# A change to a kernel

A Trainium2 kernel in raw Bass for eight cores. Each change is traced through the code before it is run; then its result is given, and at the end why.

## The inputs

From the reference program:

~~~python
kernel_name = 'mk_macaron_d2_jaxref_r8_b60e42'
~~~

The reference program's inputs, by name, type and shape, before any split over the cores:

~~~text
L0_attn_x: float32 [16, 256, 128]
L0_attn_w_qkv: float32 [6, 128, 384]
L0_attn_w_out: float32 [6, 128, 128]
L0_attn_b_out: float32 [6, 128]
L0_attn_gamma: float32 [6, 128]
L0_attn_beta: float32 [6, 128]
L0_ffn_gate_w: float32 [8, 128]
L0_ffn_w_gate: float32 [8, 64, 128]
L0_ffn_w_up: float32 [8, 64, 128]
L0_ffn_w_down: float32 [8, 128, 64]
L1_attn_W_in: float32 [128, 512]
L1_attn_conv_k: float32 [4, 1, 256]
L1_attn_conv_b: float32 [256]
L1_attn_W_xproj: float32 [256, 48]
L1_attn_W_dt: float32 [16, 256]
L1_attn_b_dt: float32 [256]
L1_attn_A_log: float32 [256, 16]
L1_attn_D: float32 [256]
L1_attn_W_out: float32 [256, 128]
L1_ffn_wqkv: float32 [2, 128, 1536]
L1_ffn_q_scale: float32 [2, 64]
L1_ffn_k_scale: float32 [2, 64]
L1_ffn_wo: float32 [2, 512, 128]
L1_ffn_ln_g: float32 [2, 128]
L1_ffn_ln_b: float32 [2, 128]
L1_ffn_w1: float32 [2, 128, 682]
L1_ffn_b1: float32 [2, 682]
L1_ffn_w2: float32 [2, 341, 128]
L1_ffn_b2: float32 [2, 128]
~~~

## The kernel

This version passes the check below. Parts that the changes do not touch are left out, as marked.

~~~python
from contextlib import ExitStack
import numpy as np
import concourse.bass as bass
from concourse import mybir
FP32 = mybir.dt.float32
BF16 = mybir.dt.bfloat16
ALU = mybir.AluOpType
ACT = mybir.ActivationFunctionType
AX = mybir.AxisListType
P = 128
CORES = 8
BATCH, SEQ_LEN, DIM = 16, 256, 128
SEQS = BATCH // CORES
# ... lines 14 to 32 left out
    def sem(self, name):
        kind = name.split("_")[0]
        if kind not in self.sems:
            self.sems[kind], self.sem_stacks[kind] = {}, self.stack.enter_context(ExitStack())
        if name not in self.sems[kind]:
            self.sems[kind][name] = self.sem_stacks[kind].enter_context(self.nc.semaphore(name))
        return self.sems[kind][name]
# ... lines 40 to 74 left out
def place(k):
    nc = k.nc
    k.psum = k.stack.enter_context(nc.psum_tensor("psum", [P, 8, 512], FP32))
# ... lines 78 to 85 left out
    k.rot_cos = k.sbuf("rot_cos", [P, layers * (SEQ_LEN // P), 2, HEAD_DIM])
    k.rot_sin = k.sbuf("rot_sin", [P, layers * (SEQ_LEN // P), 2, HEAD_DIM])
# ... lines 88 to 90 left out
    k.ident, k.loc_wa, k.loc_wf = k.const["ident"], k.const["loc_wa"], k.const["loc_wf"]
# ... lines 92 to 108 left out
def prepare_tables(k, pool, piece, pieces):
# ... lines 110 to 112 left out
    if piece < layers:
        for tab, const, by in ((k.rot_cos, "loc_cos", "loc_scale"), (k.rot_sin, "loc_sin", "loc_scale_swapped")):
            nc.gpsimd.tensor_tensor(tab[:, T * piece:T * (piece + 1)], k.const[const],
                                    k.const[by][:, piece:piece + 1].broadcast_to([P, T, 2, HEAD_DIM]), ALU.mult)
    if piece == 1:
        nc.gpsimd.tensor_copy(k.loc_mask[:], k.const["loc_mask"])
        nc.gpsimd.tensor_copy(k.loc_ident[:], k.ident)
        pool.wait_ge(k.pack_loaded["ssm"], 16)
    if piece >= layers:
        size = 2 * SSM_STATE // (pieces - layers)
        rows = slice((piece - layers) * size, (piece - layers + 1) * size)
        nc.gpsimd.tensor_copy(k.ssm_pick[:, rows, :], k.const["ssm_pick"][:, rows].unsqueeze(2).broadcast_to([P, size, P]))
def keep_warm(k, pe, out, times):
    for _ in range(times):
        k.nc.tensor.matmul(out[:, 0:P], k.ident[:], k.ident[:], start=True, stop=True)
# ... lines 128 to 143 left out
        last = k.nc.vector.bn_stats(b.stats[:, j, :], tile(j))
# ... lines 145 to 148 left out
        last = k.nc.vector.bn_aggr(b.mv[:, j, :], b.stats[:, j, :])
# ... lines 150 to 155 left out
def norm_apply(k, dve, b, t, out, tile, done):
    dve.wait_ge(b.rstd_ready, t + 1)
    for j in range(b.tiles):
        last = k.nc.vector.tensor_scalar(out(j), tile(j), b.mv[:, j, 0:1], b.rstd[:, j:j + 1],
                                         ALU.subtract, ALU.mult)
    last.then_inc(*done)
def moe_stage(k, name, opening=False, follow=None):
    nc, psum, x = k.nc, k.psum, k.x
# ... lines 164 to 167 left out
    W = GT * P
    C = MOE_CHUNKS
    with ExitStack() as mem:
        def sb(n, shape, dtype=FP32):
            return k.sbuf(f"{name}_{n}", shape, dtype, mem)
# ... lines 173 to 190 left out
        hid = sb("hid", [P, 2, W])
# ... lines 192 to 210 left out
        def bank(u): return psum[:, 3 + u, 0:W]
        def onehot_bank(u): return psum[0:EXPERTS, 3 + u, W:2 * W]
        def gate_ps(s): return psum[:, 5 + s, 0:W]
        def up_ps(s): return psum[:, 5 + s, W:2 * W]
        MASK = psum[:, 7, 0:W]
        def tiles(ap, t):
            return ap[:, bass.ts(t, GT), :]
        def transpose_h(pe, t, u):
            pe.wait_ge(h_ready, t + 1)
            for j in range(GT):
                last = nc.tensor.transpose(bank(u)[:, j * P:(j + 1) * P], h[:, u, j, :], k.ident[:])
# ... lines 222 to 228 left out
        def transpose_scaled(pe, t, u):
            pe.wait_ge(hs_ready, t + 1)
            for j in range(GT):
                nc.tensor.transpose(bank(u)[:, j * P:(j + 1) * P], hs[:, u, j, :], k.ident[:])
            for j in range(GT):
                last = nc.tensor.transpose(onehot_bank(u)[:, j * P:(j + 1) * P],
                                           onehot[:, u, j, :], k.ident[:])
# ... lines 236 to 246 left out
        def down(pe, t, u, c):
            pe.wait_ge(hid_ready, C * t + c + 1)
            for j in range(GT):
                last = nc.tensor.matmul(bank(u)[:, j * P:(j + 1) * P], hid[:, c % 2, j * P:(j + 1) * P],
# ... lines 251 to 264 left out
        def normalize(dve, t, u):
            dve.wait_ge(rstd_ready, t + 1)
            for j in range(GT):
                last = nc.vector.tensor_scalar(h[:, u, j, :], x[:, bass.ts(GT * t + j, 1), :], mv[:, u, j, 0:1],
                                               rstd[:, u, j:j + 1], ALU.subtract, ALU.mult)
            last.then_inc(h_ready, 1)
        def choose(dve, t, u):
# ... lines 272 to 275 left out
            nc.vector.tensor_tensor(is_top[:, u], logits,
                                    top[:, u, :].unsqueeze(2).broadcast_to([P, GT, EXPERTS]),
                                    ALU.is_equal).then_inc(front[u], 1)
            dve.wait_ge(front[u], 3)
            nc.vector.tensor_tensor(ranked[:, u], is_top[:, u], rank[:], ALU.mult).then_inc(front[u], 1)
# ... lines 281 to 283 left out
            nc.vector.tensor_tensor(onehot[:, u], ranked[:, u],
                                    first[:, u, :].unsqueeze(2).broadcast_to([P, GT, EXPERTS]), ALU.is_equal)
            dve.wait_ge(tanh_ready, t + 1)
            nc.vector.tensor_scalar(rw[:, u, :], tanh[:, u, :], 0.5, 0.5, ALU.mult, ALU.add).then_inc(front[u], 1)
            dve.wait_ge(front[u], 6)
            for j in range(GT):
                last = nc.vector.tensor_scalar(hs[:, u, j, :], h[:, u, j, :], rw[:, u, j:j + 1], None, ALU.mult)
            last.then_inc(hs_ready, 1)
        def hidden(dve, t, u, c):
            s = c % 2
            dve.wait_ge(silu_ready, C * t + c + 1)
            nc.vector.tensor_tensor(su[:, s, :], silu[:, s, :], up_ps(s), ALU.mult).then_inc(su_ready, 1)
            dve.wait_ge(su_ready, C * t + c + 1)
            dve.wait_ge(mask_in_psum, C * t + c + 1)
            nc.vector.tensor_tensor(hid[:, s, :], su[:, s, :], MASK, ALU.mult).then_inc(hid_ready, 1)
        def add_result(dve, t, u):
            dve.wait_ge(out_ready, t + 1)
            nc.vector.scalar_tensor_tensor(tiles(x, t), bank(u).rearrange("p (j f) -> p j f", f=DIM), 0.5,
                                           tiles(x, t), ALU.mult, ALU.add).then_inc(x_done, 1)
        def copy_hT(act, t, u):
            act.wait_ge(hT_in_psum, t + 1)
            nc.scalar.activation(hT[:, u, :], bank(u), ACT.Copy).then_inc(hT_ready, 1)
# ... lines 306 to 308 left out
        def copy_hsT(act, t, u):
            act.wait_ge(hsT_in_psum, t + 1)
            nc.scalar.activation(hsT[:, u, :], bank(u), ACT.Copy)
            nc.scalar.activation(maskT[:, u, :], onehot_bank(u), ACT.Copy).then_inc(hsT_ready, 1)
# ... lines 313 to 409 left out
def linear_attention_stage(k, name="lin"):
    nc, psum, x, y = k.nc, k.psum, k.x, k.y
# ... lines 412 to 414 left out
    with ExitStack() as mem:
        def sb(n, shape):
            return k.sbuf(f"{name}_{n}", shape, FP32, mem)
# ... lines 418 to 430 left out
        def sem(n):
            return k.sem(f"{name}_{n}")
# ... lines 433 to 444 left out
        def part(s, bank, at, n): return psum[:, 4 * s + bank, at:at + n]
# ... lines 446 to 452 left out
        def unit(l, s): return SEQS * l + s
# ... lines 454 to 457 left out
        def transpose_h(pe, l, s):
            pe.wait_ge(h_ready, unit(l, s) + 1)
            for j in range(T):
                last = nc.tensor.transpose(hT_ps(s)[:, tile(j)], h[:, s, j, :], k.ident[:])
# ... lines 462 to 501 left out
        def inverse_q(dve, l, s):
            dve.wait_ge(exp_q_ready, unit(l, s) + 1)
            nc.vector.reciprocal(inv_q[:, s, :], sum_q[:, s, :]).then_inc(inv_q_ready, 1)
        def inverse_k(dve, l, s):
            dve.wait_ge(exp_k_ready, unit(l, s) + 1)
            nc.vector.reciprocal(inv_k[:, s, :], sum_k[:, s, :]).then_inc(inv_k_ready, 1)
        def scale_WO(dve, l, s):
            dve.wait_ge(inv_q_ready, unit(l, s) + 1)
            nc.vector.tensor_scalar(WO[:, s, :], W_out(l), inv_q[:, s, :], None, ALU.mult).then_inc(WO_ready, 1)
        def scale_q(dve, l, s):
            dve.wait_ge(qo_in_psum, unit(l, s) + 1)
            dve.wait_ge(inv_k_ready, unit(l, s) + 1)
            for j in range(T):
                last = nc.vector.tensor_scalar(qo[:, s, j, :], qo_ps(s)[:, tile(j)], inv_k[:, s, j:j + 1], None, ALU.mult)
# ... lines 516 to 535 left out
        def copy_vT(act, l, s):
            act.wait_ge(v_in_psum, unit(l, s) + 1)
            nc.scalar.activation(vT[:, s, :], v_ps(s), ACT.Copy).then_inc(vT_ready, 1)
        def copy_G(act, l, s):
            act.wait_ge(G_in_psum, unit(l, s) + 1)
            nc.scalar.activation(G[:, s, :], G_ps(s), ACT.Copy).then_inc(G_ready, 1)
        def add_bias(pool, l, s):
            settle(pool, h_ready, unit(l, s) + 1)
            rows = y[:, rows_of(s), :]
            nc.gpsimd.tensor_tensor(rows, rows, bias[:, l:l + 1, :].broadcast_to([P, T, DIM]), ALU.add).then_inc(bias_added, 1)
# ... lines 546 to 624 left out
def state_space(k, name, mem):
    nc, psum, x = k.nc, k.psum, k.x
    GT = SEQ_LEN // P
    GROUPS = TILES // GT
    W = GT * P
    GS = W // SEQ_LEN
    C = SSM_INNER // P
# ... lines 632 to 639 left out
    def sb(n, shape, dtype=FP32):
        return k.sbuf(f"{name}_{n}", shape, dtype, mem)
# ... lines 642 to 690 left out
    FA, FB = psum[:, 0, 0:W], psum[:, 1, 0:W]
    def b_bank(n): return psum[:, 4 + n % 2, 0:W]
    C_BANK = psum[:, 6, 0:W]
    DRIVE_BANK = psum[:, 2, 0:C * W].rearrange("p (c w) -> p c w", c=C)
    WARM_BANK = psum[:, 3, :]
# ... lines 696 to 698 left out
    def y_bank(c): return psum[:, 7, c * W:(c + 1) * W]
# ... lines 700 to 702 left out
    def pe_front(pe, n, t, u):
        if n == 3:
            pe.wait_ge(h_ready, t + 1)
            for j in range(GT):
                last = nc.tensor.transpose(FB[:, j * P:(j + 1) * P], h[:, j, :], k.ident[:])
# ... lines 708 to 744 left out
    def accumulate(pe, t, n, before):
# ... lines 746 to 748 left out
        for c in range(C):
            last = nc.tensor.matmul(y_bank(c), k.ident[:], read[:, n % DEPTH, c, :],
# ... lines 751 to 781 left out
    def dve_front(dve, n, t, u):
# ... lines 783 to 788 left out
        if 5 <= n < 5 + SSM_TAPS:
# ... lines 790 to 792 left out
            for c in range(C):
                src = padded[:, c, :, tap:tap + SEQ_LEN]
                if tap == 0:
                    nc.vector.tensor_scalar(conv[:, c], src, taps[:, c, 0:1], conv_b[:, c:c + 1],
                                            ALU.mult, ALU.add).then_inc(conv_steps, 1)
                else:
                    dve.wait_ge(conv_steps, C * SSM_TAPS * t + C * (tap - 1) + c + 1)
                    nc.vector.scalar_tensor_tensor(conv[:, c], src, taps[:, c, tap:tap + 1], conv[:, c],
                                                   ALU.mult, ALU.add).then_inc(conv_steps, 1)
# ... lines 802 to 811 left out
        if n == 13:
# ... lines 813 to 815 left out
            nc.vector.tensor_tensor(dtu[:, u], dt[:, u], u_act[:, u], ALU.mult).then_inc(dtu_ready, 1)
    def dve_gate(dve, t, u):
        dve.wait_ge(y_added, DEPTH + N * (t + 1))
        for c in range(C):
            last = nc.vector.scalar_tensor_tensor(gated[:, c, :], u_act[:, u, c, :], skip[:, c:c + 1],
                                                  y_bank(c), ALU.mult, ALU.add)
        last.then_inc(y_left, 1)
    def pool_gate(pool, t, u):
        settle(pool, y_left, t + 1)
        nc.gpsimd.tensor_tensor(gated[:], gated[:], z_act[:, u], ALU.mult).then_inc(gated_ready, 1)
# ... lines 826 to 829 left out
    def dve_drive(dve, t, u, n):
# ... lines 831 to 835 left out
        nc.vector.tensor_tensor(drive_of(t, n), dtu[:, u],
                                psum[:, 4 + n % 2:5 + n % 2, 0:W].broadcast_to([P, C, W]), ALU.mult).then_inc(drive_ready, 1)
    def dve_scan(dve, t, n):
# ... lines 839 to 842 left out
        nc.vector.tensor_tensor_scan(state[:, n % DEPTH].rearrange("p c w -> p (c w)"),
                                     decay[:, n % DEPTH].rearrange("p s l -> p (s l)"),
                                     drive_of(t, n).rearrange("p c w -> p (c w)"), 0.0, ALU.mult, ALU.add)\
# ... lines 846 to 863 left out
    def act_front(act, n, t, u):
        if n == 4:
            act.wait_ge(hT_in_psum, t + 1)
            nc.scalar.activation(hT[:], FB, ACT.Copy).then_inc(hT_ready, 1)
        if n == 5:
            act.wait_ge(padding_zero, 1)
            act.wait_ge(xin_in_psum, t + 1)
            for c, bank in enumerate((FA, FB)):
                last = nc.scalar.activation(padded[:, c, :, PAD:PAD + SEQ_LEN],
                                            bank.rearrange("p (q l) -> p q l", l=SEQ_LEN), ACT.Copy)
# ... lines 874 to 880 left out
        if n == 10:
            act.wait_ge(xdbl_in_psum, t + 1)
            nc.scalar.activation(dt_low[:], FA[0:SSM_RANK, :], ACT.Copy)
            nc.scalar.activation(bc[0:64, u, :], FA[0:64, :], ACT.Copy).then_inc(low_ready, 1)
# ... lines 885 to 903 left out
    def act_work(act, t, u, nxt, prev, follow):
        for n in range(N):
            act.wait_ge(c_in_psum, N * t + n + 1)
            act.wait_ge(read_ready, N * t + n + 1)
            nc.scalar.activation(c_row[:, n % DEPTH, :], C_BANK, ACT.Copy).then_inc(c_ready, 1)
# ... lines 909 to 918 left out
    def pool_work(pool, t, u, nxt, prev, follow):
        for n in range(N):
# ... lines 921 to 924 left out
            nc.gpsimd.tensor_tensor(read[:, s], state[:, s],
                                    c_row[:, s:s + 1, :].broadcast_to([P, C, W]), ALU.mult).then_inc(read_ready, 1)
# ... lines 927 to 934 left out
    def prepare_dve(dve):
        nc.vector.memset(padded[:], 0.0).then_inc(padding_zero, 1)
        dve.wait_ge(A_exp_ready, 1)
        nc.vector.tensor_scalar(A[:], A[:], -1.0, None, ALU.mult).then_inc(A_ready, 1)
# ... lines 939 to 941 left out
    def main(follow):
        nonlocal decay, drive, state, c_row, read, gated
        with ExitStack() as work:
            def sb(n, shape):
                return k.sbuf(f"{name}_{n}", shape, FP32, work)
# ... lines 947 to 999 left out
HEADS, HEAD_DIM, WINDOW = 8, 64, 64
INNER = HEADS * HEAD_DIM
# ... lines 1002 to 1004 left out
def local_attention(k, name, mem):
    nc, psum, x, y = k.nc, k.psum, k.x, k.y
    T = SEQ_LEN // P
    LAYERS = k.shapes["loc_wa"][1]
    HP = HEADS // 2
    HALF = HP // 2
    STEPS = 4
    QK = 2 * INNER
    C = HID_CHUNKS
# ... lines 1014 to 1021 left out
    def sb(n, shape, dtype=FP32):
        return k.sbuf(f"{name}_{n}", shape, dtype, mem)
# ... lines 1024 to 1031 left out
    v = sb("v", [P, SEQS, T, INNER])
    v_mid = sb("v_mid", [P, SEQS, INNER])
    outer = [NormBuffers(k, f"{name}_outer{s}", f"loc_outer{s}", T, mem) for s in range(SEQS)]
    def sem(n):
        return k.sem(f"loc_{n}")
    edge_zero, x_done = sem("edge_zero"), sem("x_done")
    y_for_attn, y_for_ffn = sem("y_for_attn"), sem("y_for_ffn")
    hT_in_psum, hT_ready = sem("hT_in_psum"), sem("hT_ready")
    v_in_psum, v_ready = sem("v_in_psum"), sem("v_ready")
    def q_and_k(what):
        return sem(f"q_{what}"), sem(f"k_{what}")
    qk_in_psum, square_ready, by_sin_ready = q_and_k("in_psum"), q_and_k("square_ready"), q_and_k("by_sin_ready")
    ss_ready, inv_norm_ready = q_and_k("ss_ready"), q_and_k("inv_norm_ready")
    sum_ready, rot_ready = q_and_k("sum_ready"), q_and_k("rot_ready")
# ... lines 1046 to 1052 stand in the diff
    fhT_in_psum, fhT_ready = sem("fhT_in_psum"), sem("fhT_ready")
    up_done, gelu_ready, hid_ready = sem("up_done"), sem("gelu_ready"), sem("hid_ready")
    ffn_in_psum, bias_added = sem("ffn_in_psum"), sem("bias_added")
    HT = psum[:, 3, 0:SEQ_LEN]
    def qk_bank(j, b): return psum[:, 2 * j + b, :]
    def v_bank(j): return psum[:, j, :]
# ... lines 1059 to 1064 stand in the diff
    def a_ps(s, c): return f_half(s, (2, 3, 1)[c], 0)
    def g_ps(s, c): return f_half(s, (2, 3, 1)[c], 1)
    def unit(l, s): return SEQS * l + s
    def rows_of(s): return slice(T * s, T * (s + 1))
    def after(eng, sem, value):
        if value > 0:
            eng.wait_ge(sem, value)
    def transpose_rows(pe, l, s):
        pe.wait_ge(y_for_attn, unit(l, s) + 1)
        for b in range(2):
            after(pe, qkT_ready[b], T * unit(l, s))
        for j in range(T):
            last = nc.tensor.transpose(HT[:, j * P:(j + 1) * P], y[:, T * s + j, :], k.ident[:])
        last.then_inc(hT_in_psum, 1)
# ... lines 1079 to 1086 left out
    def transpose_qk(pe, l, s, j, b):
# ... lines 1088 to 1093 left out
        for c in range(HP):
            last = nc.tensor.transpose(qkT_bank(j, b)[:, c * P:(c + 1) * P],
                                       qk[:, j, b * INNER + c * P:b * INNER + (c + 1) * P], k.ident[:])
        last.then_inc(qkT_in_psum[b], 1)
    def scores(pe, l, s, half):
        n = unit(l, s)
        if half == 0:
# ... lines 1101 to 1104 left out
            after(pe, oT_ready, 2 * n - 1)
            after(pe, y_for_ffn, n)
        else:
            after(pe, oT_ready, 2 * n)
            after(pe, prob_T_ready, STEPS * n)
        for e in range(2):
            nc.tensor.matmul(score_bank(2 * half + e), ident_bf[:], mask[:], start=True, stop=False, skip_group_check=True)
        W = WINDOW
        blocks = ((slice(0, P), slice(0, P), 0, slice(0, P)),
                  (slice(0, P), slice(P, P + W), 1, slice(P, P + W)),
                  (slice(0, W), slice(P + W, 2 * P), 1, slice(W, P)),
                  (slice(W, P), slice(P + W, 2 * P), 1, slice(P + W, 2 * P)))
        for c in range(HALF):
            for rows, cols, j, keys in blocks:
                for e in range(2):
                    d = slice(HEAD_DIM * e, HEAD_DIM * (e + 1))
                    last = nc.tensor.matmul(score_bank(2 * half + e)[rows, 2 * c * P + cols.start:2 * c * P + cols.stop],
                                            qT[d, s, HALF * half + c, j * P + rows.start:j * P + rows.stop],
                                            kT[d, s, HALF * half + c, keys],
# ... lines 1124 to 1130 stand in the diff
    def weighted(pe, l, s, half):
        n = unit(l, s)
        pe.wait_ge(v_ready, T * (n + 1))
        pe.wait_ge(prob_T_ready, STEPS * n + 2 * half + 2)
        for c in range(HALF):
            for cols, values in ((slice(0, P), v[:, s, 0]), (slice(P, P + WINDOW), v_mid[:, s]),
                                 (slice(P + WINDOW, 2 * P), v[:, s, 1])):
                for e in range(2):
                    head = 2 * (HALF * half + c) + e
                    last = nc.tensor.matmul(
                        o_bank(half)[HEAD_DIM * e:HEAD_DIM * (e + 1), c * SEQ_LEN + cols.start:c * SEQ_LEN + cols.stop],
# ... lines 1142 to 1147 stand in the diff
            for c in range(HP):
                last = nc.tensor.matmul(ATTN[:, j * P:(j + 1) * P], oT[:, c, j * P:(j + 1) * P], w_o(l)[:, c, :],
                                        start=(c == 0), stop=(c == HP - 1))
        last.then_inc(attn_in_psum, 1)
    def shift_rows(pe, l, s):
        pe.wait_ge(y_for_ffn, unit(l, s) + 1)
        if s == 0:
            for b in range(2):
                pe.wait_ge(qkT_ready[b], T * (unit(l, 1) + 1))
        nc.tensor.matmul(shifted_ps(s), shift[:], y[:, rows_of(s), DIM // 2:DIM], start=True, stop=False,
                         skip_group_check=True)
        nc.tensor.matmul(shifted_ps(s)[:, 1:T, :], carry[:], y[:, T * s:T * (s + 1) - 1, DIM // 2:DIM],
                         start=False, stop=True, skip_group_check=True).then_inc(shifted_in_psum, 1)
    def transpose_normed(pe, l, s):
        pe.wait_ge(fh_ready, unit(l, s) + 1)
        for j in range(T):
            last = nc.tensor.transpose(f_half(s, 1, 0)[:, j * P:(j + 1) * P], fh[:, s, j, :], k.ident[:])
        last.then_inc(fhT_in_psum, 1)
    def up(pe, l, s, c):
        pe.wait_ge(fhT_ready, unit(l, s) + 1)
        nc.tensor.matmul(g_ps(s, c), w_1(l)[:, C + c, :], fhT[:, s, :], start=True, stop=True)
        nc.tensor.matmul(a_ps(s, c), w_1(l)[:, c, :], fhT[:, s, :], start=True, stop=True).then_inc(up_done, 1)
    def down(pe, l, s, c):
        pe.wait_ge(hid_ready, C * unit(l, s) + c + 1)
        for j in range(T):
            last = nc.tensor.matmul(f_half(s, 0, 1)[:, j * P:(j + 1) * P], hid[:, s, c, j * P:(j + 1) * P],
# ... lines 1174 to 1177 left out
    def by_head(ap):
        return ap.rearrange("p (h d) -> p h d", d=HEAD_DIM)
    def table(tab, l, j, b, cols):
        return tab[:, T * l + j, b:b + 1, cols].broadcast_to([P, HEADS, cols.stop - cols.start])
    def rotate(dve, l, s, j, b):
        i = T * unit(l, s) + j
        H = HEAD_DIM // 2
        lo, hi = slice(0, H), slice(H, HEAD_DIM)
# ... lines 1186 to 1188 left out
        nc.vector.tensor_tensor(by_head(qk[:, j, b * INNER:(b + 1) * INNER]), raw,
                                table(rot_cos, l, j, b, slice(0, HEAD_DIM)), ALU.mult)
        nc.vector.tensor_tensor(out[:, :, lo], raw[:, :, hi], table(rot_sin, l, j, b, lo), ALU.mult)
        nc.vector.tensor_tensor(out[:, :, hi], raw[:, :, lo], table(rot_sin, l, j, b, hi), ALU.mult)\
# ... lines 1193 to 1197 left out
        dve.wait_ge(square_ready[b], i + 1)
        nc.vector.tensor_reduce(ss[:, s, j, of(b)], by_head(square[:, j, b * INNER:(b + 1) * INNER]), AX.X, ALU.add)\
          .then_inc(ss_ready[b], 1)
    def unit_norm(dve, l, s, j, b):
        i = T * unit(l, s) + j
        dve.wait_ge(sum_ready[b], i + 1)
        dve.wait_ge(inv_norm_ready[b], i + 1)
        half = by_head(qk[:, j])[:, of(b)]
        nc.vector.scalar_tensor_tensor(half, inv_norm[:, s, j, of(b)].unsqueeze(2).broadcast_to([P, HEADS, HEAD_DIM]),
                                       INV_NORM_MAX, half, ALU.min, ALU.mult).then_inc(rot_ready[b], 1)
    def by_row(ap):
        return ap.rearrange("p (g c) -> p g c", c=P)
    def row_tops(dve, l, s, a):
# ... lines 1211 to 1224 stand in the diff
        nc.vector.tensor_tensor(rows, ATTN.rearrange("p (j f) -> p j f", f=DIM), rows, ALU.add).then_inc(y_for_ffn, 1)
    def ffn_statistics(dve, l, s):
        n = unit(l, s)
        dve.wait_ge(shifted_in_psum, n + 1)
        for j in range(T):
            nc.vector.bn_stats(f_stats[:, s, j, 0:6], y[:, T * s + j, 0:DIM // 2])
            last = nc.vector.bn_stats(f_stats[:, s, j, 6:12], shifted_ps(s)[:, j, :])
        last.then_inc(f_stats_done, 1)
        settle(dve, f_stats_done, n + 1)
        for j in range(T):
            last = nc.vector.bn_aggr(f_mv[:, s, j, :], f_stats[:, s, j, :])
        last.then_inc(f_mean_done, 1)
        dve.wait_ge(f_mean_done, n + 1)
        nc.vector.tensor_scalar(f_var[:, s, :], f_mv[:, s, :, 1], EPS, None, ALU.add).then_inc(f_var_ready, 1)
    def ffn_normalize(dve, l, s):
        dve.wait_ge(f_rstd_ready, unit(l, s) + 1)
        for j in range(T):
            for h, src in ((0, y[:, T * s + j, 0:DIM // 2]), (1, shifted_ps(s)[:, j, :])):
                last = nc.vector.tensor_scalar(fh[:, s, j, h * DIM // 2:(h + 1) * DIM // 2], src, f_mv[:, s, j, 0:1],
                                               f_rstd[:, s, j:j + 1], ALU.subtract, ALU.mult)
        last.then_inc(fh_ready, 1)
    def ffn_affine(dve, l, s):
        dve.wait_ge(fhT_in_psum, unit(l, s) + 1)
        nc.vector.tensor_scalar(fhT[:, s, :], f_half(s, 1, 0), ln_g[:, l:l + 1], ln_b[:, l:l + 1],
                                ALU.mult, ALU.add).then_inc(fhT_ready, 1)
    def hidden(dve, l, s, c):
        dve.wait_ge(gelu_ready, C * unit(l, s) + c + 1)
        nc.vector.scalar_tensor_tensor(hid[:, s, c, :], a_ps(s, c), b1[:, 2 * C * l + c:2 * C * l + c + 1],
                                       gelu[:, s, c, :], ALU.add, ALU.mult).then_inc(hid_ready, 1)
# ... lines 1254 to 1259 left out
    def shifted_copy(dst, src, done):
        H = DIM // 2
        nc.scalar.activation(dst[0:H, :], src[0:H, :], ACT.Copy).then_inc(done, 1)
        nc.scalar.activation(dst[H:DIM, 1:SEQ_LEN], src[H:DIM, 0:SEQ_LEN - 1], ACT.Copy).then_inc(done, 1)
# ... lines 1264 to 1270 left out
    def copy_v(act, l, s, j):
        act.wait_ge(v_in_psum, T * unit(l, s) + j + 1)
        half = slice(WINDOW, P) if j == 0 else slice(0, WINDOW)
        nc.scalar.activation(v_mid[half, s, :], v_bank(j)[half, :], ACT.Copy)
        nc.scalar.activation(v[:, s, j, :], v_bank(j), ACT.Copy).then_inc(v_ready, 1)
    def copy_qkT(act, l, s, j, b):
        act.wait_ge(qkT_in_psum[b], T * unit(l, s) + j + 1)
        nc.scalar.activation((qT, kT)[b][:, s, :, j * P:(j + 1) * P],
                             qkT_bank(j, b).rearrange("p (c n) -> p c n", n=P), ACT.Copy).then_inc(qkT_ready[b], 1)
    def exponential(act, l, s, a):
        act.wait_ge(top_ready, STEPS * unit(l, s) + a + 1)
        for g in range(STEPS):
            cols = slice(g * P, (g + 1) * P)
            last = nc.scalar.activation(prob[:, a, cols], score_bank(a)[:, cols], ACT.Exp,
                                        bias=neg_top[:, a, g:g + 1], accum_out=total[:, a, g:g + 1])
        last.then_inc(exp_ready, 1)
# ... lines 1287 to 1297 stand in the diff
        nc.scalar.activation(gelu[:, s, c, :], g_ps(s, c), ACT.Gelu, bias=b1[:, i:i + 1]).then_inc(gelu_ready, 1)
    def add_sin(pool, l, s, j, b):
        i = T * unit(l, s) + j
        settle(pool, by_sin_ready[b], i + 1)
        half = slice(b * INNER, (b + 1) * INNER)
        nc.gpsimd.tensor_tensor(qk[:, j, half], qk[:, j, half], by_sin[:, j, half], ALU.add)\
          .then_inc(sum_ready[b], 1)
    def inverse_norms(pool, l, s, j, b):
        pool.wait_ge(ss_ready[b], T * unit(l, s) + j + 1)
        nc.gpsimd.tensor_tensor(inv_norm[:, s, j, of(b)], ss[:, s, j, of(b)], k.neg_half[:, 0:HEADS], ALU.pow)\
          .then_inc(inv_norm_ready[b], 1)
    def ffn_rstd(pool, l, s):
        pool.wait_ge(f_var_ready, unit(l, s) + 1)
        nc.gpsimd.tensor_tensor(f_rstd[:, s, :], f_var[:, s, :], k.neg_half[:, 0:T], ALU.pow).then_inc(f_rstd_ready, 1)
    def add_bias(pool, l, s):
        settle(pool, fh_ready, unit(l, s) + 1)
        rows = y[:, rows_of(s), :]
        nc.gpsimd.tensor_tensor(rows, rows, b2[:, l:l + 1, :].broadcast_to([P, T, DIM]), ALU.add).then_inc(bias_added, 1)
# ... lines 1316 to 1321 left out
    def finish(dve, s):
        dve.wait_ge(y_for_attn, SEQS * LAYERS + s + 1)
        nc.vector.scalar_tensor_tensor(x[:, rows_of(s), :], y[:, rows_of(s), :], 0.5, x[:, rows_of(s), :],
                                       ALU.mult, ALU.add).then_inc(x_done, 1)
# ... lines 1326 to 1367 left out
            copy_v(act, 0, 0, n - 14)
        if n in (16, 17):
            for j in range(T):
                copy_qkT(act, 0, 0, j, (QUERIES, KEYS)[n - 16])
    def begin_pool(pool, n):
        if n == 6:
            norm_rstd(k, pool, outer[0], 0)
        if n in (11, 12):
            add_sin(pool, 0, 0, n - 11, KEYS)
            inverse_norms(pool, 0, 0, n - 11, QUERIES)
        if n in (13, 14):
            add_sin(pool, 0, 0, n - 13, QUERIES)
        if n == 15:
# ... lines 1381 to 1396 stand in the diff
            f_rstd = sb("f_rstd", [P, SEQS, T])
            fh = sb("fh", [P, SEQS, T, DIM])
            fhT = sb("fhT", [P, SEQS, SEQ_LEN])
            gelu = sb("gelu", [P, SEQS, C, SEQ_LEN])
            hid = sb("hid", [P, SEQS, C, SEQ_LEN])
            with nc.Block() as block:
                @block.tensor
                def _(pe):
                    for l in range(LAYERS):
                        more = l + 1 < LAYERS
                        scores(pe, l, 0, 0)
                        transpose_rows(pe, l, 1)
                        project(pe, l, 1, 0, KEYS)
                        scores(pe, l, 0, 1)
                        project(pe, l, 1, 0, QUERIES)
                        project(pe, l, 1, 1, QUERIES)
                        transpose_prob(pe, l, 0, 0)
                        transpose_prob(pe, l, 0, 1)
# ... lines 1415 to 1424 stand in the diff
                        attention_out(pe, l, 0)
                        transpose_qk(pe, l, 1, 1, QUERIES)
                        shift_rows(pe, l, 0)
                        scores(pe, l, 1, 0)
                        scores(pe, l, 1, 1)
                        transpose_normed(pe, l, 0)
                        transpose_prob(pe, l, 1, 0)
                        up(pe, l, 0, 0)
                        up(pe, l, 0, 1)
                        up(pe, l, 0, 2)
                        transpose_prob(pe, l, 1, 1)
                        transpose_prob(pe, l, 1, 2)
                        transpose_prob(pe, l, 1, 3)
# ... lines 1438 to 1448 stand in the diff
                        if not more and follow:
                            follow.pe(pe, 4)
                        attention_out(pe, l, 1)
                        if more:
                            project(pe, l + 1, 0, 0, QUERIES)
                        if not more:
                            keep_warm(k, pe, psum[:, 3, :], WARM["tail_out"])
                        shift_rows(pe, l, 1)
                        if not more and follow:
                            follow.pe(pe, 6)
                        if more:
                            project(pe, l + 1, 0, 1, QUERIES)
                            project(pe, l + 1, 0, 1, KEYS)
                        if not more:
                            keep_warm(k, pe, psum[:, 3, :], WARM["tail_normed"])
                        transpose_normed(pe, l, 1)
                        if more:
                            project_v(pe, l + 1, 0, 1)
                            keep_warm(k, pe, psum[:, 7, :], WARM["loc_normed1"])
# ... lines 1468 to 1471 left out
                        if not more:
                            keep_warm(k, pe, psum[:, 3, :], WARM["tail_up"])
# ... lines 1474 to 1482 left out
                        down(pe, l, 1, 1)
                        if more:
                            transpose_qk(pe, l + 1, 0, 0, QUERIES)
                            transpose_qk(pe, l + 1, 0, 1, QUERIES)
                        down(pe, l, 1, 2)
                @block.vector
                def _(dve):
                    outer_statistics(dve, 1)
                    outer_apply(dve, 1)
                    if follow:
                        follow.prepare_dve(dve)
                    for l in range(LAYERS):
                        more = l + 1 < LAYERS
# ... lines 1496 to 1534 stand in the diff
                            finish(dve, 0)
                        if not more and follow:
                            follow.dve(dve, 2)
                            follow.dve(dve, 3)
                            follow.dve(dve, 5)
                            follow.dve(dve, 6)
                            follow.dve(dve, 7)
                            follow.dve(dve, 8)
                        add_attention(dve, l, 1)
                        if more:
                            head_squares(dve, l + 1, 0, 0, KEYS)
                        ffn_statistics(dve, l, 1)
                        if more:
# ... lines 1548 to 1574 left out
                def _(act):
                    if follow:
                        follow.prepare_act(act)
                    for l in range(LAYERS):
                        more = l + 1 < LAYERS
                        copy_hT(act, l, 1)
                        exponential(act, l, 0, 0)
                        exponential(act, l, 0, 1)
                        square_qk(act, l, 1, 0, KEYS)
                        exponential(act, l, 0, 2)
                        square_qk(act, l, 1, 0, QUERIES)
                        copy_prob_T(act, l, 0, 0)
                        exponential(act, l, 0, 3)
                        copy_prob_T(act, l, 0, 1)
                        copy_prob_T(act, l, 0, 2)
# ... lines 1590 to 1600 stand in the diff
                        exponential(act, l, 1, 0)
                        exponential(act, l, 1, 1)
                        exponential(act, l, 1, 2)
                        exponential(act, l, 1, 3)
                        copy_prob_T(act, l, 1, 0)
                        gate(act, l, 0, 0)
                        gate(act, l, 0, 1)
                        gate(act, l, 0, 2)
# ... lines 1609 to 1620 stand in the diff
                            square_qk(act, l + 1, 0, 1, QUERIES)
                        if not more and follow:
                            follow.act(act, 5)
                        if more:
                            square_qk(act, l + 1, 0, 1, KEYS)
                            copy_v(act, l + 1, 0, 1)
                        if not more and follow:
                            follow.act(act, 9)
                        gate(act, l, 1, 0)
                        if more:
                            copy_v(act, l + 1, 0, 0)
                            copy_qkT(act, l + 1, 0, 0, KEYS)
                        gate(act, l, 1, 1)
# ... lines 1634 to 1644 left out
                def _(pool):
                    norm_rstd(k, pool, outer[1], 0)
                    for l in range(LAYERS):
# ... lines 1648 to 1657 left out
                        add_bias(pool, l, 0)
                        if more:
                            add_sin(pool, l + 1, 0, 0, KEYS)
                            inverse_norms(pool, l + 1, 0, 0, KEYS)
                        if not more and follow:
                            follow.pool(pool, 2)
                        ffn_rstd(pool, l, 1)
                        if more:
                            inverse_norms(pool, l + 1, 0, 0, QUERIES)
                            inverse_norms(pool, l + 1, 0, 1, QUERIES)
                            add_sin(pool, l + 1, 0, 1, KEYS)
                        add_bias(pool, l, 1)
                        if more:
# ... lines 1671 to 1677 stand in the diff
    with nc.Block() as block:
        @block.sync
        def _(sp):
            sp.dma_start(k.dram["out"], k.x[:]).then_inc(k.stored, 16)
            sp.wait_ge(k.stored, 16)
def build(nc, dram, shapes):
    with ExitStack() as stack:
        k = Core(nc, dram, shapes, stack)
        place(k)
        local = local_attention(k, "loc", stack)
        with ExitStack() as opening:
            load_stage(k, opening)
            moe_stage(k, "moe1", opening=True)
# ... lines 1691 to 1700 left out
def shape_constants():
    c = {"ident": np.eye(P, dtype=np.float32)}
    expert_of = 2 * np.arange(MOE_CHUNKS)[:, None] + np.arange(P)[None, :] // EXPERT_HID
    c["moe_sel"] = (np.arange(EXPERTS)[:, None, None] == expert_of[None]).astype(np.float32)
    c["moe_rank"] = np.broadcast_to(EXPERTS - np.arange(EXPERTS, dtype=np.float32), (P, 2, EXPERTS))
# ... lines 1706 to 1709 left out
    half = np.arange(0, HEAD_DIM, 2, dtype=f)
    inv_freq = f(1.0) / f(10000.0) ** (half / f(HEAD_DIM))
    pos = np.arange(SEQ_LEN, dtype=f)
    angle = pos[:, None] * inv_freq[None, :]
    base = (half + f(0.4 * HEAD_DIM)) / f(1.4 * HEAD_DIM)
# ... lines 1715 to 1717 left out
    def by_tile(v):
        return v.reshape(SEQ_LEN // P, P, 2, HEAD_DIM).swapaxes(0, 1).astype(f)
# ... lines 1720 to 1722 left out
    own, before, never = j <= i, j >= i, np.zeros((WINDOW, WINDOW), bool)
# ... lines 1724 to 1730 left out
def layouts(i):
# ... lines 1732 to 1740 left out
    a["lin_bias"] = np.broadcast_to(i["L0_attn_b_out"], (P,) + i["L0_attn_b_out"].shape)
# ... lines 1742 to 1758 left out
    hid = i["L1_ffn_w2"].shape[1]
    def pad(v, axis):
        width = [(0, 0)] * v.ndim
        width[axis] = (0, HID_CHUNKS * P - hid)
# ... lines 1763 to 1765 left out
    a["loc_wf"] = np.concatenate([pad(w1[..., :hid], 2), pad(w1[..., hid:], 2), w2], axis=2).swapaxes(0, 1)
    b1 = np.stack([pad(b1[:, :hid], 1), pad(b1[:, hid:], 1)], axis=1)
    a["loc_b1"] = b1.reshape(layers * 2 * HID_CHUNKS, P).T
    a["loc_b2"] = np.broadcast_to(i["L1_ffn_b2"], (P,) + i["L1_ffn_b2"].shape)
# ... lines 1770 to 1772 left out
    a["loc_scale"] = np.broadcast_to(scale, (P,) + scale.shape)
    a["loc_scale_swapped"] = np.broadcast_to(np.roll(scale, HEAD_DIM // 2, axis=-1), (P,) + scale.shape)
    return a
PACKS = {
    "first": ("ident", "moe_gate", "moe_rank", "moe_sel"),
# ... lines 1778 to 1808 left out
~~~

## The check

Each version is built for the chip and then run in the instruction-level simulator with its race detector on. The run must end, and the outputs must be finite and agree with the reference within bounds. A version can fail by a data race, a semaphore race, a deadlock, NaN or inf, wrong values, a read of memory that it has not written, or a refusal by the build. The simulator fills memory that was never written with NaN and refuses most reads of bytes that still belong to an earlier tile. The race detector takes semaphore waits and drains, with what follows from them, as order. Queue order serves between TensorE's matmuls and transposes, except in the row-tile case below; on another engine it does not order a compute instruction's write after an earlier compute instruction's read, whatever the distance. It also counts as data races, when nothing orders them, two engines on one PSUM bank and 32-partition quadrant, reads included; two matmuls from different row tiles of one tiling mode into one bank and quadrant; and two Pool instructions in which different Q7 cores both read or both write the same 16 partitions, the cores being counted from each operand's start partition. A wait on an engine's compute instruction covers its earlier compute instructions. Most reads of SBUF or PSUM bytes last written under another tensor's name are refused, padding included.

## Change 1, to the kernel above

~~~diff
--- before.py
+++ after.py
@@ -1046,7 +1046,8 @@
     qkT_in_psum, qkT_ready = q_and_k("T_in_psum"), q_and_k("T_ready")
     scores_in_psum, top_ready = sem("scores_in_psum"), sem("top_ready")
     exp_ready, inv_total_ready = sem("exp_ready"), sem("inv_total_ready")
-    prob_ready, prob_T_in_psum, prob_T_ready = sem("prob_ready"), sem("prob_T_in_psum"), sem("prob_T_ready")
+    prob_T_in_psum, prob_T_ready = sem("prob_T_in_psum"), sem("prob_T_ready")
+    totals_in_psum, totals_ready = sem("totals_in_psum"), sem("totals_ready")
     oT_in_psum, oT_ready, attn_in_psum = sem("oT_in_psum"), sem("oT_ready"), sem("attn_in_psum")
     shifted_in_psum, f_stats_done, f_mean_done = sem("shifted_in_psum"), sem("f_stats_done"), sem("f_mean_done")
     f_var_ready, f_rstd_ready, fh_ready = sem("f_var_ready"), sem("f_rstd_ready"), sem("fh_ready")
@@ -1059,6 +1060,7 @@
     def qkT_bank(j, b): return psum[:, (2 + b, b)[j], :]
     def score_bank(a): return psum[:, 4 + a, :]
     def o_bank(half): return psum[:, 4 + 2 * half, :]
+    def total_bank(half): return psum[:, 5 + 2 * half, :]
     ATTN = psum[:, 5, 0:SEQ_LEN]
     def f_half(s, bank, half): return psum[:, 4 * s + bank, half * SEQ_LEN:(half + 1) * SEQ_LEN]
     def shifted_ps(s): return f_half(s, 0, 0)[:, 0:T * DIM // 2].rearrange("p (j f) -> p j f", j=T)
@@ -1124,7 +1126,7 @@
                                             start=False, stop=True, skip_group_check=True)
         last.then_inc(scores_in_psum, 1)
     def transpose_prob(pe, l, s, a):
-        pe.wait_ge(prob_ready, STEPS * unit(l, s) + a + 1)
+        pe.wait_ge(exp_ready, STEPS * unit(l, s) + a + 1)
         for g in range(4):
             last = nc.tensor.transpose(score_bank(a)[:, g * P:(g + 1) * P], prob[:, a, g * P:(g + 1) * P], k.ident[:])
         last.then_inc(prob_T_in_psum, 1)
@@ -1142,6 +1144,13 @@
                         values[:, HEAD_DIM * head:HEAD_DIM * (head + 1)],
                         prob_T[:, 2 * half + e, 2 * c * P + cols.start:2 * c * P + cols.stop], start=True, stop=True)
         last.then_inc(oT_in_psum, 1)
+    def spread_totals(pe, l, s, half):
+        n = unit(l, s)
+        pe.wait_ge(inv_total_ready, 2 * n + half + 1)
+        pe.wait_ge(prob_T_ready, STEPS * n + 2 * half + 2)
+        for g in range(STEPS):
+            last = nc.tensor.transpose(total_bank(half)[:, g * P:(g + 1) * P], inv_total[:, half, g * P:(g + 1) * P], k.ident[:])
+        last.then_inc(totals_in_psum, 1)
     def attention_out(pe, l, s):
         pe.wait_ge(oT_ready, 2 * unit(l, s) + 2)
         for j in range(T):
@@ -1211,14 +1220,18 @@
         dve.wait_ge(scores_in_psum, 2 * unit(l, s) + a // 2 + 1)
         nc.vector.tensor_reduce(neg_top[:, a, :], by_row(score_bank(a)), AX.X, ALU.max, negate=True)\
           .then_inc(top_ready, 1)
-    def divide(dve, l, s, a):
-        i = STEPS * unit(l, s) + a
-        dve.wait_ge(exp_ready, i + 1)
-        nc.vector.reciprocal(inv_total[:, a, :], total[:, a, :]).then_inc(inv_total_ready, 1)
-        dve.wait_ge(inv_total_ready, i + 1)
-        nc.vector.tensor_tensor(by_row(prob[:, a]), by_row(prob[:, a]),
-                                inv_total[:, a, :].unsqueeze(2).broadcast_to([P, STEPS, P]),
-                                ALU.mult).then_inc(prob_ready, 1)
+    def invert_totals(dve, l, s, half):
+        dve.wait_ge(exp_ready, STEPS * unit(l, s) + 2 * half + 2)
+        nc.vector.reciprocal(inv_total[:, half].rearrange("p (g e d) -> p e g d", e=2, d=HEAD_DIM),
+                             total[:, 2 * half:2 * half + 2, :].unsqueeze(3).broadcast_to([P, 2, STEPS, HEAD_DIM]))\
+          .then_inc(inv_total_ready, 1)
+    def divide(dve, l, s, half):
+        dve.wait_ge(oT_in_psum, 2 * unit(l, s) + half + 1)
+        dve.wait_ge(totals_ready, 2 * unit(l, s) + half + 1)
+        after(dve, attn_in_psum, unit(l, s))
+        nc.vector.tensor_tensor(oT[:, HALF * half:HALF * (half + 1), :],
+                                o_bank(half).rearrange("p (c n) -> p c n", n=SEQ_LEN),
+                                inv_T[:, half].rearrange("p (c n) -> p c n", n=SEQ_LEN), ALU.mult).then_inc(oT_ready, 1)
     def add_attention(dve, l, s):
         dve.wait_ge(attn_in_psum, unit(l, s) + 1)
         rows = y[:, rows_of(s), :]
@@ -1287,11 +1300,9 @@
     def copy_prob_T(act, l, s, a):
         act.wait_ge(prob_T_in_psum, STEPS * unit(l, s) + a + 1)
         nc.scalar.activation(prob_T[:, a, :], score_bank(a), ACT.Copy).then_inc(prob_T_ready, 1)
-    def copy_oT(act, l, s, half):
-        act.wait_ge(oT_in_psum, 2 * unit(l, s) + half + 1)
-        after(act, attn_in_psum, unit(l, s))
-        nc.scalar.activation(oT[:, HALF * half:HALF * (half + 1), :],
-                             o_bank(half).rearrange("p (c n) -> p c n", n=SEQ_LEN), ACT.Copy).then_inc(oT_ready, 1)
+    def copy_totals(act, l, s, half):
+        act.wait_ge(totals_in_psum, 2 * unit(l, s) + half + 1)
+        nc.scalar.activation(inv_T[:, half], total_bank(half), ACT.Copy).then_inc(totals_ready, 1)
     def gate(act, l, s, c):
         act.wait_ge(up_done, C * unit(l, s) + c + 1)
         i = 2 * C * l + C + c
@@ -1381,16 +1392,17 @@
             for j in range(T):
                 inverse_norms(pool, 0, 0, j, KEYS)
     def run(follow):
-        nonlocal neg_top, total, inv_total, prob, prob_T, oT, f_stats, f_mv, f_var, f_rstd, fh, fhT, gelu, hid
+        nonlocal neg_top, total, inv_total, prob, prob_T, oT, inv_T, f_stats, f_mv, f_var, f_rstd, fh, fhT, gelu, hid
         with ExitStack() as work:
             def sb(n, shape):
                 return k.sbuf(f"{name}{1 if follow else 2}_{n}", shape, FP32, work)
             neg_top = sb("neg_top", [P, STEPS, STEPS])
             total = sb("total", [P, STEPS, STEPS])
-            inv_total = sb("inv_total", [P, STEPS, STEPS])
+            inv_total = sb("inv_total", [P, 2, 512])
             prob = sb("prob", [P, STEPS, 512])
             prob_T = sb("prob_T", [P, STEPS, 512])
             oT = sb("oT", [P, HP, SEQ_LEN])
+            inv_T = sb("inv_T", [P, 2, 512])
             f_stats = sb("f_stats", [P, SEQS, T, 2 * 6])
             f_mv = sb("f_mv", [P, SEQS, T, 2])
             f_var = sb("f_var", [P, SEQS, T])
@@ -1415,10 +1427,12 @@
                         project(pe, l, 1, 1, KEYS)
                         transpose_prob(pe, l, 0, 2)
                         project_v(pe, l, 1, 0)
+                        transpose_prob(pe, l, 0, 3)
+                        spread_totals(pe, l, 0, 0)
                         weighted(pe, l, 0, 0)
                         project_v(pe, l, 1, 1)
-                        transpose_prob(pe, l, 0, 3)
                         transpose_qk(pe, l, 1, 0, KEYS)
+                        spread_totals(pe, l, 0, 1)
                         weighted(pe, l, 0, 1)
                         transpose_qk(pe, l, 1, 1, KEYS)
                         transpose_qk(pe, l, 1, 0, QUERIES)
@@ -1438,11 +1452,13 @@
                         down(pe, l, 0, 0)
                         down(pe, l, 0, 1)
                         down(pe, l, 0, 2)
+                        spread_totals(pe, l, 1, 0)
                         weighted(pe, l, 1, 0)
                         if not more and follow:
                             follow.pe(pe, 3)
                         if more:
                             transpose_rows(pe, l + 1, 0)
+                        spread_totals(pe, l, 1, 1)
                         weighted(pe, l, 1, 1)
                         if more:
                             project(pe, l + 1, 0, 0, KEYS)
@@ -1496,39 +1512,39 @@
                         row_tops(dve, l, 0, 0)
                         row_tops(dve, l, 0, 1)
                         rotate(dve, l, 1, 0, KEYS)
-                        divide(dve, l, 0, 0)
                         row_tops(dve, l, 0, 2)
-                        divide(dve, l, 0, 1)
                         row_tops(dve, l, 0, 3)
                         head_squares(dve, l, 1, 0, KEYS)
-                        divide(dve, l, 0, 2)
                         rotate(dve, l, 1, 0, QUERIES)
+                        invert_totals(dve, l, 0, 0)
                         unit_norm(dve, l, 1, 0, KEYS)
                         rotate(dve, l, 1, 1, KEYS)
+                        invert_totals(dve, l, 0, 1)
                         head_squares(dve, l, 1, 0, QUERIES)
                         head_squares(dve, l, 1, 1, QUERIES)
+                        divide(dve, l, 0, 0)
                         head_squares(dve, l, 1, 1, KEYS)
-                        divide(dve, l, 0, 3)
                         rotate(dve, l, 1, 1, QUERIES)
+                        divide(dve, l, 0, 1)
                         unit_norm(dve, l, 1, 0, QUERIES)
                         unit_norm(dve, l, 1, 1, KEYS)
+                        add_attention(dve, l, 0)
                         unit_norm(dve, l, 1, 1, QUERIES)
-                        add_attention(dve, l, 0)
                         ffn_statistics(dve, l, 0)
                         row_tops(dve, l, 1, 0)
                         ffn_normalize(dve, l, 0)
                         row_tops(dve, l, 1, 1)
                         row_tops(dve, l, 1, 2)
-                        divide(dve, l, 1, 0)
                         row_tops(dve, l, 1, 3)
                         ffn_affine(dve, l, 0)
-                        divide(dve, l, 1, 1)
-                        divide(dve, l, 1, 2)
-                        divide(dve, l, 1, 3)
+                        invert_totals(dve, l, 1, 0)
                         hidden(dve, l, 0, 0)
                         hidden(dve, l, 0, 1)
                         hidden(dve, l, 0, 2)
+                        invert_totals(dve, l, 1, 1)
+                        divide(dve, l, 1, 0)
                         add_ffn(dve, l, 0)
+                        divide(dve, l, 1, 1)
                         if more:
                             rotate(dve, l + 1, 0, 0, KEYS)
                         if not more:
@@ -1590,11 +1606,11 @@
                         square_qk(act, l, 1, 1, QUERIES)
                         copy_v(act, l, 1, 0)
                         square_qk(act, l, 1, 1, KEYS)
-                        copy_oT(act, l, 0, 0)
+                        copy_prob_T(act, l, 0, 3)
+                        copy_totals(act, l, 0, 0)
                         copy_v(act, l, 1, 1)
-                        copy_prob_T(act, l, 0, 3)
+                        copy_totals(act, l, 0, 1)
                         copy_qkT(act, l, 1, 0, KEYS)
-                        copy_oT(act, l, 0, 1)
                         copy_qkT(act, l, 1, 0, QUERIES)
                         copy_qkT(act, l, 1, 1, KEYS)
                         copy_qkT(act, l, 1, 1, QUERIES)
@@ -1609,12 +1625,12 @@
                         copy_prob_T(act, l, 1, 1)
                         copy_prob_T(act, l, 1, 3)
                         copy_prob_T(act, l, 1, 2)
-                        copy_oT(act, l, 1, 0)
+                        copy_totals(act, l, 1, 0)
                         if more:
                             copy_hT(act, l + 1, 0)
                         if not more and follow:
                             follow.act(act, 4)
-                        copy_oT(act, l, 1, 1)
+                        copy_totals(act, l, 1, 1)
                         if more:
                             square_qk(act, l + 1, 0, 0, KEYS)
                             square_qk(act, l + 1, 0, 0, QUERIES)
@@ -1671,7 +1687,7 @@
                             add_sin(pool, l + 1, 0, 0, QUERIES)
                             inverse_norms(pool, l + 1, 0, 1, KEYS)
                             add_sin(pool, l + 1, 0, 1, QUERIES)
-    neg_top = total = inv_total = prob = prob_T = oT = f_stats = f_mv = f_var = f_rstd = fh = fhT = gelu = hid = None
+    neg_top = total = inv_total = prob = prob_T = oT = inv_T = f_stats = f_mv = f_var = f_rstd = fh = fhT = gelu = hid = None
     return Steps(run, begin_pe, begin_dve, begin_act, begin_pool)
 def store_stage(k):
     nc = k.nc
~~~

### Trace

1. The diff, hunk by hunk.
- Semaphores: `prob_ready` goes; `totals_in_psum` and `totals_ready` come.
- `total_bank(half)` is bank 5 + 2*half, so 5 and 7.
- `transpose_prob` waits on `exp_ready` instead of `prob_ready`.
- `spread_totals` (PE): four transposes of `inv_total[:, half]` into bank 5 or 7.
- DVE: `divide` per step becomes `invert_totals` per half plus a `divide` from PSUM into `oT`.
- ACT: `copy_oT` goes; `copy_totals` fills `inv_T`.
- Buffers: `inv_total` becomes [P,2,512]; `inv_T` [P,2,512] is new.
- The PE, DVE and ACT orders are changed; `nonlocal` and the None line gain `inv_T`.

2. Does the new layout compute the same thing? Scores of head 2*(2*half+c)+e lie in `score_bank(2*half+e)` at block g = 2c+j, so `total[q, 2*half+e, g]` is the row sum. `invert_totals` writes column g*128 + e*64 + d of `inv_total[q, half]`. A 128x128 transpose of block g puts it at partition 64e+d, column g*128+q. `weighted` writes `o_bank(half)` at partitions 64e.. and column c*256+j*128+q, which is g*128+q. The indices match. Both `inv_total` halves are written whole (2*4*64 = 512 columns), so the transposes read no unwritten bytes.

3. Operands. `divide` takes one PSUM input (`o_bank`) and one SBUF input (`inv_T`), writing fp32 SBUF. The Trainium skill's PSUM page allows VectorE one PSUM tensor input. Pool takes no part. Growth is under 8 KiB per partition: `inv_total` from 64 B to 4096 B, `inv_T` 4096 B.

4. Banks 5 and 7. Is the copy of step 2*half+1 out of the bank before `spread_totals` writes? It waits `prob_T_ready >= STEPS*n + 2*half + 2`. For half 0 that covers copies 0 and 1; for half 1 all four, so the 0,1,3,2 order of sequence 1 does no harm. `attention_out` into bank 5 waits `oT_ready >= 2n+2`, and each `divide` waited `totals_ready`, so ACT has left bank 5. `scores` half 1 waits `oT_ready >= 2n`, which covers bank 7 too.

5. Reuse of SBUF. `prob`: `exponential(n+1)` waits `top_ready`, set after `scores_in_psum` of n+1, which PE issues after the transposes of n. `total`: `row_tops(n+1)` follows `invert_totals(n)` on DVE, and its increment covers that read. `inv_total`: the same `scores_in_psum` chain orders PE's reads. `inv_T`: `copy_totals(n+1)` follows `spread_totals(n+1)`, which follows `invert_totals(n+1)`, issued after `divide(n)`. `oT`: `after(dve, attn_in_psum, unit)` stands. These hold.

6. Progress, sequence 0, l = 0 (n = 0). PE: transposes 0, 1, 2, `project_v(1,0)`, transpose 3, `spread_totals(0)`, `weighted(0)`. DVE reaches `invert_totals(l,0,0)` after `rotate(l,1,0,QUERIES)`; it needs `exp_ready` 2. `divide(l,0,0)` needs `weighted(l,0,0)` and `copy_totals(l,0,0)`; ahead of those stand `project_v(1,0)`, whose bank 0 is released by rotate 0 QUERIES, and ACT's `square_qk` and `copy_prob_T(3)`. None of the printed ones needs DVE work after this divide. `divide(l,0,1)` needs `transpose_qk(l,1,0,KEYS)` to have passed, which needs `unit_norm(l,1,0,KEYS)` and bank 3, last rotated at `rotate(l,1,1,KEYS)`; both are earlier on DVE. `add_attention(l,0)` ahead of `unit_norm(l,1,1,QUERIES)` is harmless: `transpose_qk(l,1,1,QUERIES)` comes after `attention_out`.

7. Sequence 1, with `more` true. DVE: hidden 0..2, `invert_totals(l,1,1)`, `divide(l,1,0)`, `add_ffn(l,0)`, `divide(l,1,1)`. PE between the two weighted calls has `transpose_rows(pe, l + 1, 0)`, waiting `y_for_attn`. Is that raised before DVE blocks in `divide(l,1,1)`? `add_ffn(l,0)` is in front of it, so yes; ACT's `copy_hT(l+1,0)` passes too.

8. Sequence 1, last layer, with `follow`. PE order:
`weighted(pe, l, 1, 0)`, `follow.pe(pe, 3)`, `spread_totals(pe, l, 1, 1)`, `weighted(pe, l, 1, 1)`.
`follow.pe(pe, 3)` leads to `pe_front` with n == 3: `pe.wait_ge(h_ready, t + 1)`, then transposes of the state-space `h`. Who raises that semaphore? `h` is the normalised residual x, and `norm_apply` is written for DVE (`k.nc.vector.tensor_scalar`, `last.then_inc(*done)`). The wiring in `dve_front` lines 783 to 788 is left out. The printed DVE order is `add_ffn(dve, l, 0)`, `divide(dve, l, 1, 1)`, then `if not more:` `finish(dve, 0)`, then `follow.dve(dve, 2)`, `follow.dve(dve, 3)`, and so on. `finish` makes the x rows the state-space stage normalises. No `follow.dve` precedes it; only `follow.prepare_dve`, which clears padding and scales A.

9. Can DVE reach `finish`? `divide(dve, l, 1, 1)` waits `oT_in_psum >= 2*unit + 2` and `totals_ready >= 2*unit + 2`. The first is raised by `weighted(pe, l, 1, 1)` and the second needs `spread_totals(pe, l, 1, 1)`; both sit on PE behind `follow.pe(pe, 3)`. So PE waits for `h_ready`, `h_ready` waits for DVE's finish and follow steps, and DVE waits for PE. With SEQS = 2 and unit = 2l+1, `oT_in_psum` stands at 4l+3 while 4l+4 is wanted. The ring is closed.

10. Could another engine break it? ACT is in `follow.act(act, 4)`, waiting `hT_in_psum` from the same PE step, before `copy_totals(act, l, 1, 1)`. Pool's `follow.pool(pool, 2)` can only work on statistics of x that come after `finish`. In the old order the second-half evacuation was ACT's `copy_oT(act, l, 1, 1)`, and DVE first depended on `weighted(l,1,1)` after `follow.dve(dve, 2)` and `follow.dve(dve, 3)`. The new wait moves that dependence in front of them. The `name{1 if follow else 2}` tag indicates that a run with `follow` exists.

11. Weighing. Arithmetic, bank sharing and reuse all hold on the printed lines. The cycle in the last layer of the run with `follow` does not depend on timing. One unseen link is the exact line that raises the state-space `h_ready`, but its data needs `finish(dve, 0)` in any arrangement. The forecast is a deadlock between PE at `follow.pe(pe, 3)` and DVE at `divide(dve, l, 1, 1)`.

Verdict before the run: it deadlocks (chance of passing: 5 in 100).

### Result

The version deadlocked.

~~~text
DeadlockException: Deadlock detected!
simulate(): machine quiescent with 13 timeline(s) still parked — deadlock:
  Core 0: PE waits for DVE, DVE waits for PE.
  Core 0: PE is stuck at I-2331 (Matmult, kernel.py:707): ssm_h_ready (Sem231) is 0 and must be >= 1. DVE I-2714 (TensorScalarPtr, kernel.py:159) would add 1, but comes 11 instructions after I-2698, where DVE is stuck; 1 more instruction would add to it.
  Core 0: DVE is stuck at I-2698 (EventSemaphore, just before kernel.py:1232): loc_oT_in_psum (Sem150) is 7 and must be >= 8. PE I-2352 (Matmult, kernel.py:1142) would add 1, but comes 19 instructions after I-2331, where PE is stuck; 8 more instructions would add to it.
  Core 0: ACT is stuck at I-2999 (Activation, kernel.py:867): ssm_hT_in_psum (Sem232) is 0 and must be >= 1. PE I-2332 (Matmult, kernel.py:707)
~~~

## Trying a fix

Step 9 found this ring: `ssm_h_ready` at 0 of 1 holds PE in `follow.pe(pe, 3)`, and `loc_oT_in_psum` at 7 of 8 (unit 3) holds DVE in `divide(dve, l, 1, 1)`. ACT waits for `ssm_hT_in_psum`, so DVE's follow steps 2 and 3 must precede that divide.

~~~diff
--- before.py
+++ after.py
@@ -1545,5 +1545,6 @@
                         divide(dve, l, 1, 0)
                         add_ffn(dve, l, 0)
-                        divide(dve, l, 1, 1)
+                        if more or not follow:
+                            divide(dve, l, 1, 1)
                         if more:
                             rotate(dve, l + 1, 0, 0, KEYS)
@@ -1553,4 +1554,5 @@
                             follow.dve(dve, 2)
                             follow.dve(dve, 3)
+                            divide(dve, l, 1, 1)
                             follow.dve(dve, 5)
                             follow.dve(dve, 6)
~~~

DVE now reaches `norm_apply`, likely in `follow.dve(dve, 3)`, before it needs the second weighted half. PE then passes step 3, ACT passes `follow.act(act, 4)` and copies the totals, and the divide releases `attention_out`. Other layers and the run without `follow` keep their order. No count or buffer changes. The remaining risk is a left-out wait in the follow steps, or a race that the deadlock hid. Chance of passing: 85 in 100.

The patched version passed the check.

The run confirms that the ring is gone and that no race stood behind it; the patched version was not run on a chip. The patch cures the fault, since the steps that raise `ssm_h_ready` now precede the waiting divide. It gives up the early place of the last divide in the run with `follow`. That step 3 holds `norm_apply` was a guess at left-out lines. The word "must" in the reasoning for the patch was too strong: another way to open the ring is to move `spread_totals`, `weighted` and `copy_totals` for that half ahead of the follow steps on PE and ACT. That order too depends on left-out waits.

## Why change 1 failed

The rule, from the code and the message: each in-order queue stops at an unmet wait, and here each needed increment stands behind one. Before the change, `copy_oT(act, l, 1, 1)` had made this wait on ACT, and DVE first depended on the second weighted half after follow steps 2 and 3. A chip would hang too; the Trainium skill's page on debugging hangs lists unsatisfiable semaphore waits as a cause.

The trace in hindsight. The forecast was right. Steps 8 and 9 decided it, and step 10 placed ACT correctly. Steps 8 and 11 left open which line raises the state-space `h_ready`; the message settles it as the `tensor_scalar` of `norm_apply` (line 159), on DVE behind the stuck wait. The pass of the patched version bears out that the order on DVE was the fault. The claims on `project_v` releases and `add_ffn` (steps 6 and 7) and on `follow.pool(pool, 2)` (step 10) rested on left-out lines.

To carry over. When an evacuation moves from one engine to another, check for each new wait that its producer is issued before any step on the producer's queue that needs the waiting engine's later work. Do the same for every intermediate copy on a third engine.
